# A change to a kernel

A Trainium2 kernel in raw Bass. Each change is traced through the code before it is run; then its result is given, and at the end why.

## The inputs

From the reference program:

~~~python
kernel_name = 'mk_conv_attn_hybrid_d2_conv_nchw512_r4_289ad9'
~~~

The reference program's inputs, by name, type and shape:

~~~text
x: float32 [16, 128, 16, 16]
L0_conv_Wq: float32 [16, 128]
L0_conv_bq: float32 [16]
L0_conv_Wk: float32 [16, 128]
L0_conv_bk: float32 [16]
L0_conv_Wv: float32 [128, 128]
L0_conv_bv: float32 [128]
L0_conv_gamma: float32 [1]
L1_attn_Wq: float32 [128, 128]
L1_attn_Wk: float32 [128, 128]
L1_attn_Wv: float32 [128, 128]
L1_attn_Wo: float32 [128, 128]
L1_ffn_router_w: float32 [128, 8]
L1_ffn_router_b: float32 [8]
L1_ffn_w1: float32 [8, 128, 256]
L1_ffn_b1: float32 [8, 256]
L1_ffn_wg: float32 [8, 256, 256]
L1_ffn_bg: float32 [8, 256]
L1_ffn_wv: float32 [8, 256, 256]
L1_ffn_bv: float32 [8, 256]
L1_ffn_w2: float32 [8, 256, 128]
L1_ffn_b2: float32 [8, 128]
~~~

## The kernel

This version passes the check below. Parts that the changes do not touch are left out, as marked.

~~~python
from contextlib import ExitStack
import concourse.bass as bass
import numpy as np
from concourse import mybir
F32 = mybir.dt.float32
F32R = mybir.dt.float32r
BF16 = mybir.dt.bfloat16
U32 = mybir.dt.uint32
I32 = mybir.dt.int32
ALU = mybir.AluOpType
ACT = mybir.ActivationFunctionType
AX = mybir.AxisListType
B = 16
C = 128
N = 256
# ... lines 16 to 19 left out
KD = 16
H = 8
HD = 16
E = 8
TOP = 2
FF = 256
# ... lines 26 to 31 left out
QROWS = STACK + 3
# ... lines 33 to 40 left out
LANES = 12
# ... lines 42 to 92 left out
def live(b):
    return not isinstance(b, int) or 0 <= b < B
def within(j):
    return not isinstance(j, int) or 0 <= j < ST
def pick(t, i, n=1):
    return t[:, bass.ds(i, n), :].rearrange("p a n -> p (a n)")
# ... lines 99 to 123 left out
def hybrid_block(nc, x, cols, w1_t, b1, wg, bg, wv, bv2, w2, b2, pad, out):
    ctx = ExitStack()
    with ctx:
# ... lines 127 to 134 left out
        A = sb("A", [P, E, 2 * FF])
# ... lines 136 to 224 left out
        MX = [ps(f"MX{i}", [P, 2, N]) for i in range(2)]
        EX = [ps(f"EX{i}", [P, 2, N]) for i in range(2)]
        PV = ps("PV", [P, 2, N])
        W = [ps(f"W{i}", [P, 512]) for i in range(3)]
# ... lines 229 to 264 left out
        fold_w = [wgv[:], Ae_both[:], gT_both[:].rearrange("p q k n -> p q (k n)"),
                  xt_more[:].rearrange("p l k c -> p (l k c)")[:, 0:4 * FF].rearrange("p (k n) -> p k n", k=FF // P)]
        fold_w += [X[:, 4 * i:4 * i + 4, :].rearrange("p (k h) n -> p k (h n)", k=FF // P) for i in range(E - 4)]
        fold_1 = [w1s[:]] + [v[:] for v in ys] + [v[:] for v in yb] + [xT[0][:].rearrange("p (k c) -> p k c", c=C)]
# ... lines 269 to 275 left out
        banks = [t[:].rearrange("p a n -> p (a n)") for t in (*MX, *EX)] + [
            PV[:].rearrange("p a n -> p (a n)"), W[0][:], W[1][:], W[2][:]]
        gate_b = [t[:] for t in EX]
        val_b = [PV[:], W[0][:].rearrange("p (a n) -> p a n", a=2)]
        y_b = [W[1 + p][:, 0:2 * C].rearrange("p (k c) -> p k c", c=C) for p in range(2)]
        fin = [t[:].rearrange("p r n -> p (r n)").bitcast(F32)[:, 0:B // 2 * N].rearrange("p (b n) -> p b n", n=N)
               for t in (qst, kst)]
        names = """awo_ld one_ld x_ld0 x_ld1 x_ld2 x_ld3 warm_ok f_ld c_ld z_pool z_dve g_bn g_ag g_sq g_m2 g_mm g_all g_sqm g_var
            g_eps g_rstd g_shift idb_ok xn_ok xs_ok kv_mm kv_ok q_mm q_ok vk_mm vk_ok out_mm x1_ok
            t1_mm T_ok bn1 agg1 nm1_ok ve1_ok rs1_ok nb1_ok tn1_ok t2_mm xnT_ok qk_mm hi_ok rest_ok
            mid_ok lo_ok v_mm v_ok vaug_ok parts_st stack_ld mx_mm mx_ok mp0 mr0 mp1 mp2 mT_mm mT_ok
            mrow_ld ex_mm ex_ok pv_mm oT_ok rden_ok onrm_ok ao_ok wo_mm t2_ok bn2 agg2 nm2_ok ve2_ok
            rs2_ok nb2_ok tn2_ok t3_mm x2T_ok rt_mm lg_ok lneg_ok z_cum ones_ok w_ld fold_ld0 fold_ld1 fold_ld2 fold_ld3 fold_ld4 fold_ld5 fold_ld6 fold_ld7 bgv_ld bgvT_mm bgvT_ok
            fold_mm A_ok fbias_mm brow_ok browT_mm bias_ok route lexp_ok rank_mm copy_ok tag_ok gate_ok
            row_st0 row_st1 row_st2 row_st3 cend_ok cnt_mm cnt_ok tab tab_ok pad_st pad2_st slot_ld0 slot_ld1
            slot_ld2 slot_ld3 slot_ld4 slot_ld5 slot_ld6 slot_ld7 slot_ld8 slot_ld9 slot_ld10 slot_ld11 xT_mm xT_ok Ae_ok gate_mm val_mm sg_ok gT_ok
            y_mm yb_ok ys_ok b2_ld res_st0 res_st1 res_st2 res_st3 sum fin_mm fin_ok out_st
            y_ld0 y_ld1 y_ld2 y_ld3""".split()
        s = {n: sem(n) for n in names}
        def pad_slots(eng, experts, pad_ok):
            eng.wait_ge(s["cnt_ok"], 1)
            for e in experts:
                n_e = eng.value_load(cnt_i[0:1, e:e + 1], min_val=0, max_val=TOK)
# ... lines 299 to 304 stand in the diff
        block = ctx.enter_context(nc.Block())
        @block.sync
        def _(sp):
            def load_images(g):
                lo, hi = GN[g]
                sp.dma_start(X[:, lo:hi, :], x[lo:hi].rearrange("b c n -> c b n")).then_inc(s[f"x_ld{g}"], 16)
            def load_expert(e):
                if e >= 4:
                    sp.wait_ge(s["xn_ok"], 4 * (e - 3))
                    sp.wait_ge(s["xs_ok"], 4 * (e - 3))
                sp.dma_start(fold_1[e], w1_t[e].rearrange("(k f) d -> f k d", f=P)).then_inc(s[f"fold_ld{e}"], 16)
                for n, w in enumerate((wg, wv)):
                    sp.dma_start(fold_w[e][:, :, n * FF:(n + 1) * FF], w[e].rearrange("(k f) n -> f k n", f=P)
                                 ).then_inc(s[f"fold_ld{e}"], 16)
            for g in range(len(GN)):
                load_images(g)
            sp.dma_start(kst[STACK:QROWS, :, :].rearrange("p r n -> p (r n)").bitcast(F32),
                         pad[PADS].rearrange("p c -> (p c)")[0:(QROWS - STACK) * RING * H * N // 2].rearrange(
                             "(p n) -> p n", p=QROWS - STACK)).then_inc(s["one_ld"], 16)
            for j in range(4):
# ... lines 325 to 411 left out
        def _(pool):
# ... lines 413 to 421 left out
                                   ALU.pow).then_inc(s["g_rstd"], 1)
            group_roots(*GN[0], 0)
            pool.wait_ge(s["z_pool"], 5)
            pool.wait_ge(s["g_rstd"], 1)
            pool.memset(ones[:], 1.0).then_inc(s["ones_ok"], 1)
            met = (s["z_pool"], 5)
            def scatter_rows(b, q, n):
                done_after(pool, met, (s["route"], b + 1, ROUTE), (s["copy_ok"], b + 1),
                           (s["tag_ok"], b + 1), (s["gate_ok"], b + 1))
                for k in range(TPB):
                    pool.indirect_dma_start(
                        out=slots, out_offset=bass.IndirectOffsetOnAxis(ap=dest[q][:, n, k:k + 1], axis=0),
                        in_=rows[b % ROW_RING][:, n, k, :], in_offset=None
                        ).then_inc(s[f"row_st{b % ROW_RING}"], 16)
            def lo_parts(b, q):
                done(pool, s["mid_ok"], b + 1)
                done(pool, s["parts_st"], b - 1, 16)
                pool.tensor_tensor(part(parts[q], 2), halves(rest[q]), part(parts[q], 1),
                                   ALU.subtract).then_inc(s["lo_ok"], 1)
            def root_of_t(b):
# ... lines 442 to 449 stand in the diff
                    done(pool, s["ao_ok"], b - 1)
                    pool.tensor_tensor(onrm[q][:].rearrange("p b (g d) -> p g b d", g=2),
# ... lines 452 to 462 stand in the diff
                    m = mneg[q][:].rearrange("p h k -> p (h k)")
                    done_after(pool, met, (s["mx_ok"], b + 1, H), (s["mT_mm"], b - 1))
                    pool.tensor_scalar(mparts[q][:, 0, :], m, 1.0, 0.0, ALU.mult, ALU.add).then_inc(s["mp0"], 1)
                    done(pool, s["mp0"], b + 1)
                    pool.tensor_tensor(mrest[q][:], m, mparts[q][:, 0, :], ALU.subtract).then_inc(s["mr0"], 1)
                    done_after(pool, met, (s["mr0"], b + 1))
                    pool.tensor_scalar(mparts[q][:, 1, :], mrest[q][:], 1.0, 0.0, ALU.mult,
                                       ALU.add).then_inc(s["mp1"], 1)
                    done(pool, s["mp1"], b + 1)
                    pool.tensor_tensor(mparts[q][:, 2, :], mrest[q][:], mparts[q][:, 1, :],
                                       ALU.subtract).then_inc(s["mp2"], 1)
                b, q = t, p
                if front(b):
                    root(b, q, nm1, ve1, rs1, nb1, "nm1_ok", "ve1_ok", "rs1_ok", "nb1_ok", "tn1_ok")
# ... lines 477 to 482 stand in the diff
                done(pool, s[used], b - 1, TPB)
                done(pool, s[ve_ok], b + 1)
                pool.tensor_tensor(rs[q][:], ve[q][:], neg_half[:, 0:TPB], ALU.pow).then_inc(s[rs_ok], 1)
                done(pool, s[nm_ok], b + 1)
                done(pool, s[rs_ok], b + 1)
                pool.tensor_tensor(nb[q][:], nm[q][:], rs[q][:], ALU.mult).then_inc(s[nb_ok], 1)
            group_roots(*GN[1], 1)
            root_of_t(0)
            lo_parts(0, 0)
            root_of_t(1)
            group_roots(*GN[2], 2)
            root_of_t(2)
            lo_parts(1, 1)
            root_of_t(3)
            steps(pool, step, B + 7)
            for j in range(ST):
                for k in range(2):
                    pool.wait_ge(s["ys_ok"], 2 * j + k + 1)
                    pool.indirect_dma_start(
                        out=res, out_offset=bass.IndirectOffsetOnAxis(ap=target[j % LANES][:, k, :], axis=0),
                        in_=ys[j % 4][:, k, :], in_offset=None).then_inc(s[f"res_st{j % 4}"], 16)
        @block.scalar
        def _(act):
# ... lines 506 to 508 left out
            def head_exp(b, h):
                done(act, s["ex_mm"], b, H, h + 1)
                done(act, s["pv_mm"], b - 1, 2, h // 4 + 1)
                act.activation(prob[:, h, :, :], EX[h % 2][:], ACT.Exp, scale=SCALE).then_inc(s["ex_ok"], 1)
            def norm_x(b, p):
# ... lines 514 to 517 left out
                act.activation(xn[p][:], pick(X, b), ACT.Identity, scale=grstd[:, bass.ds(b, 1)],
                               bias=gshift[:, bass.ds(b, 1)]).then_inc(s["xn_ok"], 1)
            def norm_plus_x(b, p):
                done(act, s["x1_ok"], b - 1)
                act.activation(xs[p][:], pick(X, b), ACT.Identity, scale=grstd1[:, bass.ds(b, 1)],
                               bias=gshift[:, bass.ds(b, 1)]).then_inc(s["xs_ok"], 1)
            def layer_norm(b, q, rs, nb, tn, nb_ok, tn_ok, used):
                done_after(act, (s["c_ld"], 16), (s[nb_ok], b + 1), (s[used], b - 1))
                for k in range(TPB):
                    act.activation(tn[:, k, :], pick(T, TPB * b + k), ACT.Identity, scale=rs[q][:, k:k + 1],
# ... lines 528 to 530 left out
            def normed_columns(b, q):
                done(act, s["t2_mm"], b + 1)
                done(act, s["v_mm"], b - 1)
                act.copy(xnT[q][:], W[0][:, 0:N]).then_inc(s["xnT_ok"], 1)
            def vk_columns(b, q):
                done(act, s["vk_mm"], b + 1)
                done(act, s["out_mm"], b - 1)
                act.activation(vkz[q][0:KD, :], W[1][0:KD, 0:C], ACT.Copy,
                               scale=gamma_c).then_inc(s["vk_ok"], 1)
            def query(b, q, bank):
                done(act, s["q_mm"], b + 1)
                act.activation(qz[q][0:KD, :], bank, ACT.Identity, bias=bq_c).then_inc(s["q_ok"], 1)
            def rows_of_t(b):
                done(act, s["t1_mm"], b + 1)
                act.copy(pick(T, TPB * b, TPB), W[2][:, 0:N]).then_inc(s["T_ok"], 1)
            def hi_parts(b, q):
                done(act, s["qk_mm"], b + 1)
                done(act, s["parts_st"], b - 1, 16)
                act.copy(part(parts[q], 0), halves(W[0])).then_inc(s["hi_ok"], 1)
            def mid_parts(b, q):
                done(act, s["rest_ok"], b + 1)
                act.copy(part(parts[q], 1), halves(rest[q])).then_inc(s["mid_ok"], 1)
            def values(b, bank):
                done(act, s["v_mm"], b + 1)
                done(act, s["vaug_ok"], b - RING + 1)
                act.copy(pick(vring, b % RING), bank).then_inc(s["v_ok"], 1)
            def rows_of_maxima(b, q):
                done(act, s["mT_mm"], b + 1)
                done(act, s["mrow_ld"], b - 1, 48)
                act.copy(mrow[q][:], W[2][0:3 * H * TPB, 0:P // 2].bitcast(BF16)).then_inc(s["mT_ok"], 1)
# ... lines 561 to 567 stand in the diff
                if live(t - 1):
                    first_norm(t - 1, o)
                if t == RAMP - 1:
                    folded(0)
                b, q = t - 6, p
                if live(b):
                    rows_sent(act, b - ROW_RING)
                    layer_norm(b, q, rs2, nb2, rows2[b % ROW_RING], "nb2_ok", "tn2_ok", "t3_mm")
                if live(t - 1):
                    normed_columns(t - 1, o)
                if front(t):
# ... lines 579 to 584 stand in the diff
                    done(act, s["rt_mm"], b - 1)
                    act.copy(x2T[q][:], W[2][:, 0:N]).then_inc(s["x2T_ok"], 1)
                if live(t - 1):
                    hi_parts(t - 1, o)
                if front(t):
                    query(t, p, W[2][0:KD, 0:N])
                if t < RAMP:
                    norm_x(t + 1, o)
                    norm_plus_x(t + 1, o)
                b, q = t - 6, p
                if live(b):
                    done(act, s["tn2_ok"], b + 1, TPB)
                    r = rows[b % ROW_RING]
                    act.copy(r[:, 1, :, 0:C], r[:, 0, :, 0:C]).then_inc(s["copy_ok"], 1)
                    act.copy(r[:, :, :, C + 1].bitcast(U32), tgt[:, :, bass.ds(TPB * b, TPB)]).then_inc(s["tag_ok"], 1)
                if live(t - 1):
                    mid_parts(t - 1, o)
                b, q = t - 4, p
                if live(b):
                    done(act, s["v_ok"], b + 1)
                    done(act, s["pv_mm"], b - 1, 2)
                    act.copy(vaug[q][:, :, :, 0:HD].rearrange("p k h d -> p (k h) d"),
                             pick(vring, b % RING).rearrange("p (r d) -> p r d", d=HD)
                             ).then_inc(s["vaug_ok"], 1)
                if live(t - 1):
                    values(t - 1, W[2][:, 0:N])
# ... lines 611 to 617 stand in the diff
                if live(b):
                    done(act, s["lneg_ok"], b + 1)
                    for k in range(TPB):
                        act.activation(lexp[q][:, k, :], lg[q][:, k, :], ACT.Exp,
                                       bias=lneg[q][:, k, :]).then_inc(s["lexp_ok"], 1)
                if e and t != B + 3:
                    for h in range(3):
                        head_exp(t - 4, h)
                if front(t):
                    rows_of_t(t)
# ... lines 628 to 633 stand in the diff
                    norm_x(t + 1, o)
                if e:
                    head_exp(t - 4, 6)
                if e:
                    head_exp(t - 4, 7)
                if t >= RAMP and live(t + 1):
# ... lines 640 to 651 stand in the diff
            norm_plus_x(0, 0)
            spare_q, spare_v = EX[0][0:KD, 0, :], PV[:, 0, :]
            query(0, 0, spare_q)
            vk_columns(0, 0)
            rows_of_t(0)
            norm_x(1, 1)
            first_norm(0, 0)
            normed_columns(0, 0)
            query(1, 1, spare_q)
            vk_columns(1, 1)
            norm_plus_x(1, 1)
            hi_parts(0, 0)
            norm_x(2, 0)
            rows_of_t(1)
            mid_parts(0, 0)
            values(0, spare_v)
            norm_plus_x(2, 0)
            query(2, 0, spare_q)
            vk_columns(2, 0)
            norm_x(3, 1)
            rows_of_t(2)
            norm_plus_x(3, 1)
            first_norm(1, 1)
            query(3, 1, spare_q)
            normed_columns(1, 1)
            vk_columns(3, 1)
            hi_parts(1, 1)
            rows_of_t(3)
            mid_parts(1, 1)
            values(1, spare_v)
            steps(act, step, B + 6)
            pad_slots(act, range(E // 2, E), "pad2_st")
            folded(7)
            act.wait_ge(s["tab_ok"], 2)
            words = expert_words(act, packed)
            act.wait_ge(s["lo_ok"], B)
            act.wait_ge(s["fold_mm"], E)
            act.wait_ge(s["fbias_mm"], E)
            act.wait_ge(s["bias_ok"], 2)
            for j in range(-2, ST + 1):
                i, q = j + 2, j % 2
                if within(i):
                    need(act, s["xT_mm"], i + 1)
                    need(act, s["val_mm"], i - 1)
                    act.copy(xT[q][:], MX[q][:, 0, :]).then_inc(s["xT_ok"], 1)
                i, q = j, j % 2
                if within(i):
                    e = expert_of(act, words, i)
                    need(act, s["gT_ok"], i - 1, 2)
                    act.wait_ge(s["gate_mm"], i + 1)
                    for k in range(2):
                        act.activation(sg[q][:, k, :], gate_b[q][:, k, :], ACT.Silu,
                                       bias=bias[:, bass.ds(e, 1), k:k + 1].rearrange("p o n -> p (o n)")
                                       ).then_inc(s["sg_ok"], 1)
                i, q = j - 1, (j - 1) % 2
                if within(i):
# ... lines 708 to 713 left out
            for n, bank in enumerate(banks):
                act.wait_ge(s["fin_mm"], n + 1)
                act.copy(pick(fin[n // 4], 2 * (n % 4), 2), bank).then_inc(s["fin_ok"], 1)
        @block.vector
        def _(dve):
# ... lines 719 to 737 left out
            def group_variance(lo, hi, again, means=None):
                v = slice(lo, hi)
                if means is None:
                    means = MX[0][:, 0, 2 * lo:2 * hi]
# ... lines 742 to 831 left out
            def row_max(b, p, c):
# ... lines 833 to 836 left out
                dve.tensor_reduce(mneg[p][:, 2 * pair:2 * pair + 2, k], MX[c % 2][:], AX.X, ALU.max,
                                  negate=True).then_inc(s["mx_ok"], 1)
            def stats(b, q, st, ag, ve, nm, ready, bn, agg, ve_ok, nm_ok, used, route):
                done_after(dve, met, (s[ready], b + 1))
                for k in range(TPB):
                    dve.bn_stats(st[q][:, k, :], pick(T, TPB * b + k)).then_inc(s[bn], 1)
# ... lines 843 to 850 left out
            def key_values(b, q):
                done(dve, s["kv_mm"], b + 1)
                done(dve, s["vk_mm"], b - 1)
                dve.tensor_tensor(kvT[q][:], W[1][:, 0:TPB * (C + KD)].rearrange("p (k n) -> p k n", k=TPB),
                                  bkv_b.rearrange("p (o n) -> p o n", o=1).broadcast_to([P, TPB, C + KD]),
                                  ALU.add).then_inc(s["kv_ok"], 1)
            def first_sum(b, q):
# ... lines 858 to 860 left out
                dve.tensor_tensor(x1[q][:], W[1][:, 0:N], xs[q][:], ALU.add).then_inc(s["x1_ok"], 1)
            def first_stats(b, q, route):
                stats(b, q, st1, ag1, ve1, nm1, "T_ok", "bn1", "agg1", "ve1_ok", "nm1_ok", "nb1_ok", route)
            def remainder(b, q):
                done(dve, s["hi_ok"], b + 1)
                done(dve, s["lo_ok"], b - 1)
                dve.tensor_tensor(halves(rest[q]), halves(W[0]), part(parts[q], 0),
                                  ALU.subtract).then_inc(s["rest_ok"], 1)
            def bias_rows(i):
                dve.wait_ge(s["lo_ok"], B)
                dve.wait_ge(s["fbias_mm"], 4 * i + 4)
                dve.tensor_copy(brow[i], EX[i][:].rearrange("p a n -> p (a n)")).then_inc(s["brow_ok"], 1)
            def bias_columns(i):
                dve.wait_ge(s["browT_mm"], i + 1)
                v = EX[i][:].rearrange("p a n -> p (a n)").rearrange("p (e m r) -> p e m r", e=E // 2, r=32)
# ... lines 876 to 878 left out
            def attended_sum(b):
                done(dve, s["wo_mm"], b + 1)
                dve.tensor_tensor(pick(T, TPB * b, TPB), pick(T, TPB * b, TPB), W[0][:, 0:N],
# ... lines 882 to 884 left out
            def step(t, p):
# ... lines 886 to 900 left out
                if live(b):
                    done(dve, s["pv_mm"], b + 1, 2)
                    done(dve, s["onrm_ok"], b - 1)
                    dve.transpose(oT[q][:].rearrange("p a r -> p (a r)"),
                                  PV[:].rearrange("p a n -> p (a n)")).then_inc(s["oT_ok"], 1)
                    done(dve, s["oT_ok"], b + 1)
                    dve.reciprocal(rden[q][:], oT[q][:, :, HD]).then_inc(s["rden_ok"], 1)
                if t == B + 3:
                    dve.wait_ge(s["bgvT_mm"], 1)
                    dve.tensor_copy(bgvT[:], MX[1][:, 0, 0:4 * E]).then_inc(s["bgvT_ok"], 1)
# ... lines 911 to 918 left out
                if live(t - 1):
                    remainder(t - 1, o)
                if t == LAST_GROUP:
                    group_variance(*GN[3], 3, W[1][:, 0:2 * (B - GN[3][0])])
                b, q = t - 6, p
                if live(b):
                    done(dve, s["rt_mm"], b + 1)
                    dve.tensor_tensor(lg[q][:], W[1][:, 0:TPB * E].rearrange("p (k e) -> p k e", k=TPB),
                                      along(rb_b, TPB), ALU.add).then_inc(s["lg_ok"], 1)
                    done(dve, s["lg_ok"], b + 1)
                    route = router(b, q)
                else:
                    route = iter(())
                def maximum(c):
                    next(route, None)
                    row_maxima(c)
                    next(route, None)
                next(route, None)
                if t == B + 4:
                    attended_sum(t - 5)
# ... lines 939 to 945 stand in the diff
                if t == LAST_GROUP + 1:
                    group_scales(*GN[3], 3)
                maximum(5)
                next(route, None)
                if live(t - 5) and t != B + 4:
                    attended_sum(t - 5)
                maximum(6)
                next(route, None)
                maximum(7)
                if front(t):
                    first_stats(t, p, route)
                b, q = t - 5, o
                if live(b) and t != B + 4:
                    second_stats(b, q, route)
                if t in (LAST_GROUP - 2, LAST_GROUP - 1):
                    lo, hi = GN[3]
                    channel_stats(*((lo, (lo + hi) // 2), ((lo + hi) // 2, hi))[t - LAST_GROUP + 2])
                if t == LAST_GROUP - 1:
                    channel_moments(*GN[3], 3)
                for _ in route:
                    pass
                if t == B + 4:
                    bias_rows(0)
# ... lines 969 to 981 left out
            first_sum(2, 0)
            channel_moments(*GN[2], 2)
            key_values(3, 1)
            group_variance(*GN[2], 2)
            first_stats(2, 0, iter(()))
            group_scales(*GN[2], 2)
            first_sum(3, 1)
            remainder(1, 1)
            first_stats(3, 1, iter(()))
            dve.wait_ge(s["c_ld"], 16)
            dve.tensor_copy(tri[:], col["lower"]).then_inc(s["idb_ok"], 1)
            steps(dve, step, B + 7)
            n_tab = [0]
            def tab(ins):
                n_tab[0] += 1
                ins.then_inc(s["tab"], 1)
                dve.wait_ge(s["tab"], n_tab[0])
            dve.tensor_tensor(cend[:], cum[1][:, 1], mask[1][:, 1], ALU.add).then_inc(s["cend_ok"], 1)
            dve.wait_ge(s["cnt_mm"], 1)
# ... lines 1001 to 1006 stand in the diff
            tab(dve.tensor_tensor(upto[:], along(tiles_e[:], E), upto_c.rearrange("p (a b) -> p a b", a=E),
                                  ALU.mult))
            tab(dve.tensor_reduce(ends[:], upto[:], AX.X, ALU.add))
            tab(dve.tensor_tensor(past, tile_no.rearrange("p (j o) -> p j o", o=1).broadcast_to([P, ST, E]),
                                  along(ends[:], ST), ALU.is_ge))
            tab(dve.tensor_reduce(te[:], past, AX.X, ALU.add))
            tab(dve.tensor_tensor(pastn, past, along(tiles_e[:], ST), ALU.mult))
            tab(dve.tensor_reduce(tstart[:], pastn, AX.X, ALU.add))
            tab(dve.tensor_tensor(toff[:], tile_no, tstart[:], ALU.subtract))
            tab(dve.tensor_scalar(toff2[:], toff[:], float(PAIR), None, ALU.mult))
            dve.scalar_tensor_tensor(table_b[:], te[:], float(SLOTS), toff2[:], ALU.mult,
                                     ALU.add).then_inc(s["tab_ok"], 1)
            tab(dve.memset(te1[:], 0.0))
            tab(dve.tensor_scalar(te1[:, 0:ST], te[:], float(E - 1), None, ALU.min))
            tab(dve.tensor_tensor(te8[:], te1[:].rearrange("p (g u) -> p g u", u=8), along(powers, WORDS), ALU.mult))
            with nc.allow_low_precision(reason="whole numbers below 2 ** 24, summed in float32"):
                dve.tensor_reduce(packed[:], te8[:], AX.X, ALU.add).then_inc(s["tab_ok"], 1)
            bias_columns(0)
            bias_columns(1)
# ... lines 1026 to 1030 left out
            dve.wait_ge(s["A_ok"], E)
            for j in range(-2, ST + 1):
                i, q = j + 2, j % 2
                if within(i):
                    need(dve, s["val_mm"], i - 1)
                    dve.tensor_copy(Ae[q], pick(A, expert_of(dve, words, i))).then_inc(s["Ae_ok"], 1)
# ... lines 1037 to 1059 left out
        def _(pe):
            def group_means(lo, hi, again, means=None):
                pe.wait_ge(s["g_m2"], again + 1)
                if means is None:
                    means = MX[0][:, 0, 2 * lo:2 * hi]
# ... lines 1065 to 1072 left out
            def max_scores(b, c):
# ... lines 1074 to 1079 left out
                for u in range(2):
                    h = 2 * pair + u
                    mm = pe.matmul(MX[c % 2][:, u, :], stack(qst, b, h, k * P, P), stack(kst, b, h),
                                   start=True, stop=True)
                mm.then_inc(s["mx_mm"], 1)
            def exp_scores(b, h):
# ... lines 1086 to 1088 left out
                for k in range(TPB):
                    mm = pe.matmul(EX[h % 2][:, k, :], stack(kst, b, h, k * P, P, QROWS),
                                   stack(qst, b, h, rows=QROWS), start=True, stop=True)
                mm.then_inc(s["ex_mm"], 1)
            def weigh(b, q, g):
                if g == 0:
                    done(pe, s["vaug_ok"], b + 1)
                    done(pe, s["oT_ok"], b)
                    if b == 0:
                        pe.wait_ge(s["A_ok"], 2)
                done(pe, s["ex_ok"], b, H, 4 * g + 4)
                for k in range(TPB):
                    for j in range(4):
                        mm = pe.matmul(PV[32 * j:32 * j + 32, g, :], vaug[q][:, k, 4 * g + j, :],
                                       prob[:, 4 * g + j, k, :], start=(k == 0), stop=(k == TPB - 1))
                mm.then_inc(s["pv_mm"], 1)
            def key_values(b, q):
                done(pe, s["xn_ok"], b + 1)
                done(pe, s["x1_ok"], b)
                for k in range(TPB):
                    mm = pe.matmul(W[1][:, k * (C + KD):(k + 1) * (C + KD)], xn[q][:, k * P:(k + 1) * P],
                                   wkv, start=True, stop=True)
                mm.then_inc(s["kv_mm"], 1)
            def query(b, q, bank):
                if b < RAMP:
                    done(pe, s["q_ok"], b)
                pe.matmul(bank, wq, xn[q][:], start=True, stop=True).then_inc(s["q_mm"], 1)
            def value_by_key(b, q):
                done(pe, s["kv_ok"], b + 1)
                for k in range(TPB):
                    mm = pe.matmul(W[1][0:KD, 0:C], kvT[q][:, k, C:C + KD], kvT[q][:, k, 0:C],
                                   start=(k == 0), stop=(k == TPB - 1))
                mm.then_inc(s["vk_mm"], 1)
            def conv_output(b, q):
                done(pe, s["vk_ok"], b + 1)
                done(pe, s["q_ok"], b + 1)
                pe.matmul(W[1][:, 0:N], vkz[q][:], qz[q][:], start=True, stop=True).then_inc(s["out_mm"], 1)
            def rows_of_t(b, q):
                done(pe, s["x1_ok"], b + 1)
                if b < RAMP:
                    done(pe, s["T_ok"], b)
                for k in range(TPB):
                    mm = pe.transpose(W[2][:, k * P:(k + 1) * P], x1[q][:, k * P:(k + 1) * P], ident)
                mm.then_inc(s["t1_mm"], 1)
            def normed_columns(b, q):
                done(pe, s["tn1_ok"], b + 1, TPB)
                for k in range(TPB):
                    mm = pe.transpose(W[0][:, k * P:(k + 1) * P], tn1[q][:, k, :], ident)
                mm.then_inc(s["t2_mm"], 1)
            def query_keys(b, q):
                done(pe, s["xnT_ok"], b + 1)
                pe.matmul(W[0][:, 0:N], awq, xnT[q][:], start=True, stop=True)
                pe.matmul(W[0][:, N:2 * N], awk, xnT[q][:], start=True, stop=True).then_inc(s["qk_mm"], 1)
            def values(b, q, bank):
                if b < RAMP:
                    done(pe, s["v_ok"], b)
                for k in range(TPB):
                    mm = pe.matmul(bank[:, k * C:(k + 1) * C], xnT[q][:, k * P:(k + 1) * P], awv,
                                   start=True, stop=True)
                mm.then_inc(s["v_mm"], 1)
            def projection(b, q):
                done(pe, s["ao_ok"], b + 1)
                done(pe, s["rest_ok"], b + 5)
                done(pe, s["t2_ok"], b)
                for k in range(TPB):
                    mm = pe.matmul(W[0][:, k * C:(k + 1) * C], ao[q][:, k * P:(k + 1) * P], awo[:],
                                   start=True, stop=True)
                mm.then_inc(s["wo_mm"], 1)
            def ranks(b, q):
                done(pe, s["route"], b, ROUTE, ROUTE - 4)
                if b == B - 2:
                    pe.wait_ge(s["oT_ok"], B)
                else:
                    done(pe, s["T_ok"], b + 7)
                    done(pe, s["mT_ok"], b + 4)
                pe.matmul(rank_bank(b), tri[:], mask[q][:].rearrange("p k e -> p (k e)"),
                          start=True, stop=False)
# ... lines 1166 to 1183 stand in the diff
            def fold_whole(*experts):
                for e in experts:
                    for k in range(FF // P):
                        fold(e, k)
            def fold_bias(*experts):
                for e in experts:
                    pe.wait_ge(s[f"fold_ld{e}"], 48)
                    pe.wait_ge(s["ex_ok"], B * H)
                    i, at = e // 4, e % 4 * P
                    for k in range(FF // P):
                        for n in range(4):
                            mm = pe.matmul(EX[i][32 * n:32 * n + 32].rearrange("p a n -> p (a n)")[:, at:at + P],
                                           b1c[:, e, k:k + 1].broadcast_to([P, 32]),
                                           fold_w[e][:, k, n * P:(n + 1) * P],
                                           start=(k == 0), stop=(k == FF // P - 1))
                    mm.then_inc(s["fbias_mm"], 1)
            def bias_to_columns(i):
                pe.wait_ge(s["brow_ok"], i + 1)
                for n in range(4):
                    mm = pe.transpose(EX[i][:].rearrange("p a n -> p (a n)")[:, n * P:(n + 1) * P],
                                      brow[i][:, n * P:(n + 1) * P], ident)
                mm.then_inc(s["browT_mm"], 1)
            def step(t, p):
# ... lines 1207 to 1219 left out
                if t == RAMP:
                    normed_columns(t - 1, o)
                    value_by_key(t, p)
                    fold(1, 0)
                    query_keys(t - 1, o)
                    pe.wait_ge(s["z_pool"], 5)
                    pe.wait_ge(s["one_ld"], 16)
                    pe.wait_ge(s["ones_ok"], 1)
                    pe.wait_ge(s["idb_ok"], 2)
                    pe.wait_ge(s["A_ok"], 1)
                    pe.wait_ge(s["awo_ld"], 16 * 8)
                b, q = t - 4, p
                if live(b):
                    done_after(pe, (s["c_ld"], 16), (s["mp2"], b + 1), (s["T_ok"], t), (s["v_ok"], t - 1))
                    pe.transpose(W[2][0:3 * H * TPB, 0:P // 2].bitcast(BF16),
                                 mparts[q][:].rearrange("p a r -> p (a r)"), idb[:]).then_inc(s["mT_mm"], 1)
                if t == RAMP:
                    maxima(0)
                if t in (B + 4, B + 6):
                    ranks(t - 7, o)
                if live(t - 5):
# ... lines 1241 to 1246 stand in the diff
                maxima(1)
                if front(t) and t != RAMP:
                    value_by_key(t, p)
# ... lines 1250 to 1255 stand in the diff
                    done(pe, s["T_ok"], t)
                    done(pe, s["mT_ok"], t - 3)
                    if t != B + 5:
                        done(pe, s["route"], t - 7, ROUTE, ROUTE - 3)
                    for k in range(TPB):
# ... lines 1261 to 1267 stand in the diff
                    pe.transpose(MX[1][:, 0, 0:4 * E], bgvr[:], ident[0:4 * E, 0:4 * E]).then_inc(s["bgvT_mm"], 1)
                if live(t - 1) and t != RAMP:
                    query_keys(t - 1, o)
                if front(t):
                    done(pe, s["x2T_ok"], t - 5)
                    done(pe, s["T_ok"], t)
                    done(pe, s["mT_ok"], t - 3)
                    query(t, p, W[2][0:KD, 0:N])
                if t == LAST_GROUP:
                    done(pe, s["vk_ok"], t + 1)
                    group_means(*GN[3], 3, W[1][:, 0:2 * (B - GN[3][0])])
                b, q = t - 6, p
                if live(b):
# ... lines 1281 to 1301 stand in the diff
                    done(pe, s["x2T_ok"], t - 5)
                    if t == RAMP - 1:
                        pe.wait_ge(s["T_ok"], RAMP)
                    values(t - 1, o, W[2][:, 0:N])
                maxima(4)
                exps(0)
                if front(t):
                    done(pe, s["lg_ok"], t - 5)
                    if t == LAST_GROUP:
# ... lines 1311 to 1331 stand in the diff
            spare_q, spare_v = EX[0][0:KD, 0, :], PV[:, 0, :]
            key_values(0, 0)
            query(0, 0, spare_q)
            value_by_key(0, 0)
            conv_output(0, 0)
            group_means(*GN[1], 1)
            rows_of_t(0, 0)
            key_values(1, 1)
            query(1, 1, spare_q)
            pe.wait_ge(s["c_ld"], 16)
            normed_columns(0, 0)
            value_by_key(1, 1)
            query_keys(0, 0)
            conv_output(1, 1)
            values(0, 0, spare_v)
            rows_of_t(1, 1)
            key_values(2, 0)
            query(2, 0, spare_q)
            value_by_key(2, 0)
            conv_output(2, 0)
            rows_of_t(2, 0)
            key_values(3, 1)
            query(3, 1, spare_q)
            group_means(*GN[2], 2)
            value_by_key(3, 1)
            normed_columns(1, 1)
            conv_output(3, 1)
            query_keys(1, 1)
            rows_of_t(3, 1)
            values(1, 1, spare_v)
            fold_whole(0)
            steps(pe, step, B + 7)
# ... lines 1364 to 1370 stand in the diff
            pe.wait_ge(s["bias_ok"], 2)
            words = expert_words(pe, packed)
            for j in range(-2, ST + 1):
                i, q = j + 2, j % 2
                if within(i):
                    pe.wait_ge(s[f"slot_ld{i % LANES}"], 16 * (i // LANES + 1))
                    need(pe, s["xT_ok"], i - 1)
                    for k in range(2):
                        mm = pe.transpose(MX[q][:, 0, k * P:(k + 1) * P], xt[i % LANES][:, k, 0:C], ident)
                    mm.then_inc(s["xT_mm"], 1)
                i, q = j, j % 2
                if within(i):
                    need(pe, s["sg_ok"], i - 1, 2)
                    pe.wait_ge(s["Ae_ok"], i + 1)
                    pe.wait_ge(s["xT_ok"], i + 1)
                    for n in range(4):
                        if n == 2:
                            need(pe, s["gT_ok"], i - 1, 2)
                        o = (gate_b, val_b)[n // 2][q][:, n % 2, :]
                        f = slice(n * P, (n + 1) * P)
                        mm = pe.matmul(o, Ae[q][:, f], xT[q][:], start=True, stop=True)
                        if n % 2 == 1:
                            mm.then_inc(s[("gate_mm", "val_mm")[n // 2]], 1)
                i, q = j - 1, (j - 1) % 2
                if within(i):
# ... lines 1396 to 1398 left out
                    for u in range(2):
                        for k in range(FF // P):
                            mm = pe.matmul(y_b[q][:, u, :], gT[q][:, k, u * P:(u + 1) * P],
                                           w2s[:, bass.ds(e, 1), k, :].rearrange("p o c -> p (o c)"),
                                           start=(k == 0), stop=(k == FF // P - 1))
                    mm.then_inc(s["y_mm"], 1)
            free = ((s["xT_ok"], ST), (s["sg_ok"], 2 * ST), (s["gT_ok"], 2 * ST), (s["yb_ok"], ST))
            for n, bank in enumerate(banks):
# ... lines 1407 to 1410 left out
                for k in range(4):
                    pe.matmul(bank[:, k * P:(k + 1) * P], T[:, 4 * n + k, :], ident, start=(k == 0), stop=False)
            for n, bank in enumerate(banks):
                pe.wait_ge(s["sum"], n + 1)
                for k in range(4):
                    mm = pe.matmul(bank[:, k * P:(k + 1) * P], y0[:, 4 * n + k, :], ident, start=False, stop=(k == 3))
                mm.then_inc(s["fin_mm"], 1)
# ... lines 1418 to 1450 left out
~~~

## The check

Each version is built for the chip and then run in the instruction-level simulator with its race detector on. The run must end, and the outputs must be finite and agree with the reference within bounds. A version can fail by a data race, a semaphore race, a deadlock, NaN or inf, wrong values, a read of memory that it has not written, or a refusal by the build. The simulator fills memory that was never written with NaN and refuses most reads of bytes that still belong to an earlier tile.

## Change 1, to the kernel above

~~~diff
--- before.py
+++ after.py
@@ -299,6 +299,12 @@
                 eng.dma_start(slots[bass.ds(n_e + e * SLOTS, PAIR), :], pad[e]).then_inc(s[pad_ok], 16)
         def rank_bank(b):
             return (PV[:, 0] if b == B - 2 else W[2])[:, 0:TPB * E]
+        def fold_bank(e):
+            if 2 <= e < 6:
+                return W[1][:]
+            return ((EX[1], PV)[e] if e < 2 else MX[e % 2])[:].rearrange("p a n -> p (a n)")
+        def fold_step(e):
+            return B + e // 2
         def rows_sent(eng, b):
             if b >= 0:
                 eng.wait_ge(s[f"row_st{b % ROW_RING}"], 16 * TOP * TPB * (b // ROW_RING + 1))
@@ -442,8 +448,6 @@
                 root(b, b % 2, nm1, ve1, rs1, nb1, "nm1_ok", "ve1_ok", "rs1_ok", "nb1_ok", "tn1_ok")
             def step(t, p):
                 o = 1 - p
-                if t == B + 4:
-                    scatter_rows(t - 7, o, 0)
                 b, q = t - 5, o
                 if live(b):
                     done(pool, s["rden_ok"], b + 1)
@@ -452,11 +456,11 @@
                                        oT[q][:, :, 0:HD].rearrange("p (g b) d -> p g b d", g=2),
                                        rden[q][:].rearrange("p (g b o) -> p g b o", g=2, o=1).broadcast_to([P, 2, 8, HD]),
                                        ALU.mult).then_inc(s["onrm_ok"], 1)
-                if live(t - 7) and t != B + 4:
+                if live(t - 7):
                     scatter_rows(t - 7, o, 0)
                 if live(t - 1):
                     lo_parts(t - 1, o)
-                if live(t - 7):
+                if live(t - 7) and t != B + 4:
                     scatter_rows(t - 7, o, 1)
                 b, q = t - 3, o
                 if live(b):
@@ -477,6 +481,8 @@
                 b, q = t - 5, o
                 if live(b):
                     root(b, q, nm2, ve2, rs2, nb2, "nm2_ok", "ve2_ok", "rs2_ok", "nb2_ok", "tn2_ok")
+                if t == B + 4:
+                    scatter_rows(t - 7, o, 1)
                 if t == LAST_GROUP:
                     group_roots(*GN[3], 3)
             def root(b, q, nm, ve, rs, nb, nm_ok, ve_ok, rs_ok, nb_ok, used):
@@ -561,7 +567,7 @@
             def folded(*experts):
                 for e in experts:
                     act.wait_ge(s["fold_mm"], e + 1)
-                    act.copy(pick(A, e), ((EX[1], PV)[e] if e < 2 else MX[e % 2])[:].rearrange("p a n -> p (a n)")).then_inc(s["A_ok"], 1)
+                    act.copy(pick(A, e), fold_bank(e)).then_inc(s["A_ok"], 1)
             def step(t, p):
                 o = 1 - p
                 e = live(t - 4)
@@ -579,6 +585,8 @@
                     vk_columns(t, p)
                 if t == RAMP:
                     rows_of_maxima(t - 4, p)
+                if t in (fold_step(2), fold_step(4)):
+                    folded(2 * (t - B))
                 b, q = t - 6, p
                 if live(b):
                     done(act, s["t3_mm"], b + 1)
@@ -611,7 +619,7 @@
                 if t == RAMP:
                     folded(1)
                 if t == B + 3:
-                    folded(2)
+                    folded(6)
                     for h in range(3):
                         head_exp(t - 4, h)
                 b, q = t - 6, p
@@ -628,6 +636,8 @@
                 if e:
                     head_exp(t - 4, 3)
                     head_exp(t - 4, 4)
+                if t in (fold_step(2), fold_step(4)):
+                    folded(2 * (t - B) + 1)
                 if e:
                     head_exp(t - 4, 5)
                 if t >= RAMP and live(t + 1):
@@ -640,12 +650,8 @@
                     norm_plus_x(t + 1, o)
                 if live(t - 3) and t != RAMP - 1:
                     rows_of_maxima(t - 3, o)
-                if t == B + 3:
-                    folded(3)
                 if t == B + 4:
-                    folded(4)
-                if t == B + 5:
-                    folded(5, 6)
+                    folded(7)
             act.wait_ge(s["f_ld"], 16)
             act.dma_start(cs[:, N_FIRST:], cols[:, N_FIRST:]).then_inc(s["c_ld"], 16)
             norm_x(0, 0)
@@ -939,7 +945,6 @@
                     second_stats(t - 5, o, iter(()))
                 if t == B + 5:
                     send_to_slots(t - 7, o)
-                    bias_rows(1)
                 row_maxima(3, 4)
                 if front(t):
                     first_sum(t, p)
@@ -1001,6 +1006,7 @@
             dve.wait_ge(s["pv_mm"], 2 * B)
             tab(dve.tensor_copy(cnt[:], W[0][:, 0:E]))
             dve.tensor_copy(cnt_i[:], cnt[:]).then_inc(s["cnt_ok"], 1)
+            bias_rows(1)
             tab(dve.tensor_tensor(cmp_, cnt[:].rearrange("p (e o) -> p e o", o=1).broadcast_to([P, E, MAXT]),
                                   along(slot_step, E), ALU.is_gt))
             tab(dve.tensor_reduce(tiles_e[:], cmp_, AX.X, ALU.add))
@@ -1166,18 +1172,19 @@
                 pe.matmul(rank_bank(b), ones[:], cum[q][:].rearrange("p k e -> p (k e)"),
                           start=False, stop=True).then_inc(s["rank_mm"], 1)
             def fold(e, k):
-                early = e < 2
                 if k == 0:
                     pe.wait_ge(s[f"fold_ld{e}"], 48)
                     if e == 1:
                         pe.wait_ge(s["v_ok"], 2)
-                    if not early:
+                    if 2 <= e < 6:
+                        pe.wait_ge(s["x1_ok"], B)
+                        pe.wait_ge(s["lg_ok"], fold_step(e) - (5 if e % 2 else 6))
+                        pe.wait_ge(s["A_ok"], e)
+                    if e >= 6:
                         pe.wait_ge(s["mx_ok"], B * H)
-                        pe.wait_ge(s["A_ok"], max(2, e - 1))
-                    if e == 3:
+                    if e == 7:
                         pe.wait_ge(s["bgvT_ok"], 1)
-                bank = (EX[1], PV)[e] if early else MX[e % 2]
-                mm = pe.matmul(bank[:].rearrange("p a n -> p (a n)"), fold_1[e][:, k, :], fold_w[e][:, k, :],
+                mm = pe.matmul(fold_bank(e), fold_1[e][:, k, :], fold_w[e][:, k, :],
                                start=(k == 0), stop=(k == FF // P - 1))
                 if k == FF // P - 1:
                     mm.then_inc(s["fold_mm"], 1)
@@ -1241,6 +1248,8 @@
                     weigh(t - 5, o, 1)
                 if live(t - 7) and t < B + 4:
                     ranks(t - 7, o)
+                if t == B + 3:
+                    fold_whole(6)
                 if live(t - 1) and t != RAMP:
                     done(pe, s["t2_ok"], t - 5)
                     normed_columns(t - 1, o)
@@ -1250,6 +1259,8 @@
                 maxima(2)
                 if t == RAMP:
                     fold(1, 1)
+                if t in (fold_step(2), fold_step(4)):
+                    fold_whole(2 * (t - B))
                 b, q = t - 6, p
                 if live(b):
                     done(pe, s["tn2_ok"], b + 1, TPB)
@@ -1261,7 +1272,7 @@
                         mm = pe.transpose(W[2][:, k * P:(k + 1) * P], rows2[b % ROW_RING][:, k, :], ident)
                     mm.then_inc(s["t3_mm"], 1)
                 if t == B + 4:
-                    fold(4, 0)
+                    fold(7, 0)
                 if t == B + 3:
                     pe.wait_ge(s["bgv_ld"], 48)
                     pe.wait_ge(s["mx_ok"], B * H)
@@ -1281,21 +1292,20 @@
                     done(pe, s["x2T_ok"], b + 1)
                     done(pe, s["vk_ok"], t + 1)
                     done(pe, s["x1_ok"], t)
+                    if fold_step(2) <= t <= fold_step(4) + 1:
+                        pe.wait_ge(s["A_ok"], 2 * (t - B) + (t <= fold_step(4)))
                     for k in range(TPB):
                         mm = pe.matmul(W[1][:, k * E:(k + 1) * E], x2T[q][:, k * P:(k + 1) * P], rw,
                                        start=True, stop=True)
                     mm.then_inc(s["rt_mm"], 1)
-                if t == B + 3:
-                    fold_whole(2)
                 if t == B + 4:
-                    fold(4, 1)
+                    fold(7, 1)
                     projection(t - 5, o)
-                    fold_bias(*range(E))
+                    fold_bias(0, 1, 2, 3)
                 if t == B + 5:
                     ranks(t - 7, o)
+                    fold_bias(4, 5, 6, 7)
                     bias_to_columns(0)
-                    bias_to_columns(1)
-                    fold_whole(5, 6)
                 maxima(3)
                 if live(t - 1):
                     done(pe, s["q_ok"], t + 1)
@@ -1311,21 +1321,21 @@
                         pe.wait_ge(s["g_all"], 4)
                     conv_output(t, p)
                 exps(1)
+                if t in (fold_step(2), fold_step(4)):
+                    fold(2 * (t - B) + 1, 0)
                 maxima(5)
                 if live(t - 5) and t != B + 4:
                     projection(t - 5, o)
                 exps(2)
+                if t in (fold_step(2), fold_step(4)):
+                    fold(2 * (t - B) + 1, 1)
                 maxima(6)
                 if front(t):
                     done(pe, s["v_ok"], t)
                     rows_of_t(t, p)
                 exps(3)
                 maxima(7)
-                if t == B + 3:
-                    fold(3, 0)
                 exps(4, 5)
-                if t == B + 3:
-                    fold(3, 1)
                 if live(t - 4):
                     weigh(t - 4, p, 0)
                 exps(6, 7)
@@ -1364,7 +1374,7 @@
             pe.wait_ge(s["cend_ok"], 1)
             pe.wait_ge(s["t2_ok"], B)
             pe.matmul(W[0][:, 0:E], ones[:], cend[:], start=True, stop=True).then_inc(s["cnt_mm"], 1)
-            fold_whole(7)
+            bias_to_columns(1)
             pe.wait_ge(s["tab_ok"], 2)
             pe.wait_ge(s["w_ld"], 16)
             pe.wait_ge(s["A_ok"], E)
~~~

### Trace

1. The hunks, in order.
- Helpers: `fold_bank(e)` gives EX[1], PV, W[1] for e = 2..5, then MX[0], MX[1]. `fold_step(e)` = B + e//2.
- Pool: at t == B+4 the two `scatter_rows` calls move later.
- ACT `folded`: reads `fold_bank(e)`.
- ACT steps: `folded(2*(t-B))` and `folded(2*(t-B)+1)` at B+1 and B+2, `folded(6)` at B+3, `folded(7)` at B+4. The old calls for 3, 4, 5, 6 inside `step` go.
- DVE: `bias_rows(1)` moves from B+5 to after `cnt_ok`.
- PE `fold`: new waits on `x1_ok`, `lg_ok`, `A_ok`, `mx_ok`, `bgvT_ok`.
- PE steps: folds 2..7 move, the router matmul gains an `A_ok` wait, `fold_bias` is split, and `bias_to_columns(1)` moves after the steps, where `fold_whole(7)` stood.

2. PE fold order. The prologue runs fold 0 and t = RAMP runs fold 1. t = B+1 = 17 runs `fold_whole(2)`, `fold(3,0)`, `fold(3,1)`. t = 18 runs 4 and 5, t = 19 runs 6, t = 20 runs 7 in two halves. `fold_mm` therefore rises 1..8 in expert order, and `act.wait_ge(s["fold_mm"], e + 1)` names the right fold each time.

3. Can the W[1] folds deadlock or clobber the router logits? At t = 17, fold 2 waits `lg_ok >= 17 - 6 = 11`. DVE step 16 handles b = 10 and makes `lg_ok` 11, from a router matmul PE issued in step 16. Fold 3 waits `lg_ok >= 12`, made by DVE from the matmul of this same step, issued earlier on PE. At t = 18 the numbers are 12 and 13. The last x1 sum belongs to image 15, so `x1_ok >= 16` is reached before these steps.

4. Does the router matmul overwrite an uncopied fold? It waits `A_ok >= 2*(t-B) + (t <= 18)`: 3 at t = 17, 5 at 18, 6 at 19. ACT issues `folded(2)` ahead of the x2T copy of step 17, and `folded(3)` after `head_exp(13, 4)`. Fold 4 waits `A_ok >= 4`, which covers fold 3's copy. PE issues fold(3,1) before `exps(4,5)`. ACT's `head_exp` 3 and 4 precede `folded(3)`, and they need only exps and the `weigh` of the image before, which PE can issue without `A_ok` 4. No cycle appears, and W[1] is handed over in order.

5. `done` and `maxima` bodies are left out, so exact exp positions rest on the names. `start=True` of fold(3,0) and `start=False` of fold(3,1) have only `maxima(5)`, `projection` (W[0]) and exps between them, none in W[1]. The accumulation group is not broken.

6. Folds 6 and 7. Fold 6 writes MX[0] at t = 19 after `mx_ok >= 128`, so every maximum is read. Fold 7 writes MX[1] at t = 20 after `bgvT_ok >= 1`, so the bgv transpose in MX[1] has been read. ACT copies 6 at t = 19 and 7 at t = 20. Clean so far.

7. Bias rows. `fold_bias(0,1,2,3)` fills EX[0], and DVE `bias_rows(0)` at B+4 needs `fbias_mm >= 4`. `fold_bias(4..7)` fills EX[1] at B+5, and `bias_to_columns(0)` needs `brow_ok` 1. DVE `bias_rows(1)` now follows `cnt_ok`, whose input is PE's `cnt_mm`, issued before `bias_to_columns(1)`. `brow_ok` 2 then releases PE, which feeds `bias_columns(1)`. No circle. The loads' own waits on `fbias_mm`, if any, are in lines left out.

8. Pool. At t = 20, scattering image 13 waits on route, copy, tag and gate work of image 13, none of which waits on the later image's onrm. Moving its second half behind `root` delays stores only. The waits on `row_st*` count per slot and the number of DMAs is unchanged, four per image.

9. Count of ACT copies. The removed calls are `folded(2)` and `folded(3)` at B+3, `folded(4)` at B+4 and `folded(5, 6)` at B+5. Now look after the steps: `steps(act, step, B + 6)`, `pad_slots(act, range(E // 2, E), "pad2_st")`, `folded(7)`. Is that last call touched? The ACT hunk ends with +6 lines of offset (640→650 start, 12→8 length), and the next hunk is 939→945, also +6, with nothing between. The call stays. `steps(…, B + 6)` includes t = B+4, so `folded(7)` runs twice: `A_ok` goes 0..8 inside the steps and reaches 9 after `pad_slots`.

10. Who may touch MX[1] and A[7] between? PE before the slot loop waits `tab_ok` 2, `w_ld` 16, `A_ok >= E` = 8 and `bias_ok` 2. `A_ok` is already 8 from the step copy, so it no longer covers ACT's second copy. `tab_ok` and `bias_ok` come from DVE and do not depend on it. In the loop, i = 0 writes MX[0] and i = 1 writes `MX[1][:, 0, …]` after `slot_ld1` and `need(pe, s["xT_ok"], 0)`, which asks for none of ACT's copies.

11. Could `slot_ld1` close it? The load can at best wait on `pad2_st`, sent by ACT DMAs issued ahead of the second `folded(7)`. A DMA's completion says nothing of a later ACT instruction. `xT_ok` 1 would be behind the copy on ACT, but PE first needs `xT_ok` 1 for gates at j = 0, after the i = 1 transpose was issued at j = -1. So ACT's read of all of MX[1] and PE's write into it are unordered. The Trainium skill's PSUM page states that two engines on one bank and quadrant at once collide.

12. Next, A[7]. DVE waits `A_ok >= E`, met at 8, then copies `pick(A, expert_of(…))` into Ae at a run-time index, and that wait does not cover ACT's second copy, which writes A[7]. In the old code this same wait needed the final copy; here it does not.

13. Weighing. The W[1] reuse, bias moves and scatter moves close. The duplicate `folded(7)` leaves an unordered pair: ACT read against PE write in MX[1]. In likely timing the ACT copy lands first and rewrites equal values, so values may well stay right, but a detector working from orderings should report the pair. The forecast is a data race.

Verdict before the run: it fails with a data race (chance of passing: 12 in 100).

### Result

The version failed with a data race.

~~~text
PsumBankConflict: PSUM bank conflict (core 0): PE WRITE(MX1) and the earlier Activation READ(MX1) both use PSUM bank 1, partitions 0-31, and nothing orders them: the earlier instruction is Activation instruction #464 and engine PE is only synchronized with Activation instructions through #459.
Prior Instruction I-3398 : ACT TensorCopy wait:S[fold_mm]>=8 out=[dt.float32@A_set+3584:[[4096, 128], [1, 512]]] in=[dt.float32@MX1_set:[[512, 128], [1, 512]]]  update:S[A_ok]++1
Current Instruction I-10302 :  PE Matmult wait:S[slot_ld1]>=16 out=[dt.float32@MX1_set:[[512, 128], [1, 128]]] in=[dt.float32@cs_set+128:[[1553, 128], [1, 128]], dt.float32@kvT1_set:[[288, 128], [1, 128]]] start_tensor_calc=True stop_tensor_calc=True is_transpose=True tile_size=(128, 128) tile_position=(0, 0) 
~~~

## Trying a fix

Steps 9 to 11 found it: I-3398, waiting `fold_mm` >= 8 and reading MX1, is a `folded(7)` copy, and I-10302 is the slot loop's transpose behind `slot_ld1`. The call after `pad_slots` is the surplus one. Removing it also makes step 12's `A_ok >= E` cover the only copy of A[7] again.

~~~diff
--- before.py
+++ after.py
@@ -688,5 +688,4 @@
             steps(act, step, B + 6)
             pad_slots(act, range(E // 2, E), "pad2_st")
-            folded(7)
             act.wait_ge(s["tab_ok"], 2)
             words = expert_words(act, packed)
~~~

With one copy per expert, `A_ok` reaches 8 only on the copy of fold 7 at B+4. The waits `A_ok` >= E on PE and DVE then cover every copy before MX[1] is rewritten or A is read. No printed wait needs a count of 9. The remaining risk is an ordering that the late copy supplied to left-out lines, or a fault later in the slot loop, which the stopped run never reached. A pass is likely. Chance of passing: 88 in 100.

The patched version passed the check.

The run confirms that one copy of fold 7 is enough: the conflict is gone and no other fault shows in the simulator; the patched version was not run on a chip. This cures the fault and gives up only a redundant copy. Removing the call at `t == B + 4` and keeping the one after `pad_slots` would also restore the count, but would give up the earlier copy; that was not run. A[7] was not tested alone.

## Why change 1 failed

Before the change, the call after `pad_slots` was the only copy of fold 7 and the eighth increment of `A_ok`, so `A_ok >= E` protected both the bank and A.

The rule is in the Trainium skill's PSUM page: two engines on one bank and quadrant at once collide, raise an error, and colliding reads mostly return wrong data. A chip has no ordering here either, so harm is possible whenever the two overlap; that was not run.

The trace in hindsight. The forecast of a data race was right. Step 9 decided it by counting `A_ok` to 9, and step 10 named the pair. The message names no pair in A; the patched version has no second write of A[7]. The pass settles, for the simulator only, the doubts of steps 5 and 7 about left-out lines. Step 11 has a slip that does not change its conclusion: PE first needs `xT_ok` 1 for the i = 2 transpose at j = 0, through `need(pe, s["xT_ok"], i - 1)`, ahead of the gates; that is still after the i = 1 transpose. Step 1 has another that changes nothing: in `fold` only `x1_ok` and `lg_ok` are new; the `mx_ok` wait of folds 6 and 7 was there before, the `A_ok` count changed for folds 3 to 5 and that wait is gone from folds 6 and 7, and the `bgvT_ok` wait moved from fold 3 to fold 7.

To carry over. When a change moves the last producer or copy of a counted series to an earlier place, check that the old call is gone: a duplicate makes a final wait such as `A_ok >= E` pass one increment early and leaves the last reader of the bank unordered unless some other wait orders it.
